# A change to a kernel

A Trainium2 kernel in raw Bass. Each change is traced through the code before it is run; then its result is given, and at the end why.

## The inputs

The reference program's inputs, by name, type and shape:

~~~text
x: float32 [1024, 512]
src: int32 [16384]
dst: int32 [16384]
L0_gnn_Wq: float32 [512, 512]
L0_gnn_bq: float32 [512]
L0_gnn_Wk: float32 [512, 512]
L0_gnn_bk: float32 [512]
L0_gnn_Wv: float32 [512, 512]
L0_gnn_bv: float32 [512]
L0_mix_W_in: float32 [512, 512]
L0_mix_b_in: float32 [512]
L0_mix_W_q: float32 [64, 4]
L0_mix_W_k: float32 [64, 4]
L0_mix_W_v: float32 [64, 64]
L0_mix_W_out: float32 [512, 512]
L0_mix_b_out: float32 [512]
L0_ffn_weight: float32 [512, 512]
L0_ffn_bias: float32 [512]
L1_gnn_Wq: float32 [2, 512, 512]
L1_gnn_bq: float32 [2, 512]
L1_gnn_Wk: float32 [2, 512, 512]
L1_gnn_Wv: float32 [2, 512, 512]
L1_gnn_Wo: float32 [2, 512, 512]
L1_gnn_bo: float32 [2, 512]
L1_gnn_W1: float32 [2, 256, 512]
L1_gnn_b1: float32 [2, 256]
L1_gnn_W2: float32 [2, 512, 256]
L1_gnn_b2: float32 [2, 512]
L1_gnn_g1: float32 [2, 512]
L1_gnn_beta1: float32 [2, 512]
L1_gnn_g2: float32 [2, 512]
L1_gnn_beta2: float32 [2, 512]
L1_gnn_ln_g: float32 [512]
L1_gnn_ln_b: float32 [512]
L1_mix_Wqkv: float32 [512, 1536]
L1_mix_Wout: float32 [512, 512]
L1_mix_bout: float32 [512]
L1_ffn_and_w1: float32 [160, 160]
L1_ffn_and_b1: float32 [160]
L1_ffn_and_w2: float32 [160, 160]
L1_ffn_and_b2: float32 [160]
L1_ffn_or_w1: float32 [160, 160]
L1_ffn_or_b1: float32 [160]
L1_ffn_or_w2: float32 [160, 160]
L1_ffn_or_b2: float32 [160]
L1_ffn_xor_w1: float32 [160, 160]
L1_ffn_xor_b1: float32 [160]
L1_ffn_xor_w2: float32 [160, 160]
L1_ffn_xor_b2: float32 [160]
~~~

## The kernel

This version passes the check below. Parts that the changes do not touch are left out, as marked.

~~~python
import numpy as np
import concourse.bass as bass
from concourse import mybir
from contextlib import ExitStack
N = 1024
D = 512
E = 16384
P = 128
TT = N // P
FC = D // P
EC = E // P
H = 8
DH = D // H
R = 4
L = 2
# ... lines 16 to 19 left out
EPS = 1e-5
NO_EDGE = -1e30
# ... lines 22 to 105 left out
        for step, i in attention_order():
# ... lines 107 to 148 left out
def build(nc, a, out):
# ... lines 150 to 154 left out
    with ctx:
        def sb(name, shape, dt=fp32):
            return ctx.enter_context(nc.sbuf_tensor(name, shape, dt))
        def sem(name):
            return ctx.enter_context(nc.semaphore(name))
        X = sb("X", [P, TT, D])
        xn_at = nc.sbuf_base
        XN = sb("XN", [P, TT, D])
        xt_at = nc.sbuf_base
        XT = sb("XT", [P, FC, N])
# ... lines 165 to 168 left out
        KR = sb("KR", [P, 2, N])
        KS0 = nc.alloc_sbuf_tensor_at("KS0", [P, 2, N], fp32r, offset=ks_at)
        ag_at = nc.sbuf_base
        AG = sb("AG", [P, FC, N])
# ... lines 173 to 178 left out
        SM = sb("SM", [P, 2, N])
# ... lines 180 to 188 left out
        st = sb("st", [P, TT, 6])
        mv = sb("mv", [P, TT, 2])
        rstd = sb("rstd", [P, TT])
# ... lines 192 to 195 left out
        bns = sb("bns", [P, 8])
# ... lines 197 to 199 left out
        ag, kr = flat(AG), flat(KR)
# ... lines 201 to 252 left out
        ucol, wcol, crow = rl[:, 8:12], bns[:, 0:4], bns[:]
# ... lines 254 to 269 left out
        zT = SM[:, 0, :]
        PTr = PT[:, 0:8192].rearrange("p (b e s n) -> p b e s n", b=2, e=2, s=TT)
        SMs = [SM[:, 0, :], SM[:, 1, :], PT[:, 8192:9216], PT[:, 9216:10240]]
        GV = XN
# ... lines 274 to 278 left out
        YS = SM[:].rearrange("p a b -> p (a b)")
# ... lines 280 to 283 left out
        W1r = nc.alloc_sbuf_tensor_at("W1r", [P, 3 * GE], fp32r, offset=qs_at + 4 * 512)
        bits = ag[:, 0:512].rearrange("p (t j n) -> p t j n", t=TT, j=4)
        m16 = ag[:, 512:544].rearrange("p (t j) -> p t j", t=TT)
        i16 = ag[:, 544:560]
        i16m = ag[:, 560:576]
        flags = ag[:, 576:608].rearrange("p (t j) -> p t j", t=TT)
        ysel = ag[:, 608:656].rearrange("p (t r k) -> p t r k", t=TT, r=2)
        pick = ag[:, 656:680].rearrange("p (t k) -> p t k", t=TT)
        res = ag[:, 688:704].rearrange("p (t r) -> p t r", t=TT)
# ... lines 293 to 298 stand in the diff
        w_loaded = [sem(f"w_loaded{s}") for s in range(WSLOTS)]
        row_loaded = [sem(f"row_loaded{s}") for s in range(2)]
        x_loaded = [sem(f"x_loaded{j}") for j in range(4)]
        idx_loaded, cols_loaded, bd_loaded, nib_loaded = (
            sem(n) for n in ("idx_loaded", "cols_loaded", "bd_loaded", "nib_loaded"))
        const_made, bd_cleared, blk_made, i16_made = (
            sem(n) for n in ("const_made", "bd_cleared", "blk_made", "i16_made"))
        pool_link, dve_link = sem("pool_link"), sem("dve_link")
        bounds_made, onehot_ready, onehot_used, mm_bounds = (
            sem(n) for n in ("bounds_made", "onehot_ready", "onehot_used", "minmax_made"))
        sums_made, bnd_made = sem("prefix_sums_made"), sem("bnd_made")
        wqn_loaded, wkn_loaded, bias_rows_loaded, wcol_made, ucol_made = (
            sem(n) for n in ("wqn_loaded", "wkn_loaded", "bias_rows_loaded", "wcol_made", "ucol_made"))
        v_loaded, mixrows_loaded, ones_row_made, x_var, x_std, x_shift_made = (
            sem(n) for n in ("v_loaded", "mixrows_loaded", "ones_row_made", "x_var", "x_std", "x_shift_made"))
        wq_rounded, m_rounded, m0_split, wv_rounded, wv_split, x0_rounded, keys_normed = (
            sem(n) for n in ("wq_rounded", "m_rounded", "m0_split", "wv_rounded", "wv_split", "x0_rounded", "keys_normed"))
        counts_floored, logs_taken, mask_made = sem("counts_floored"), sem("logs_taken"), sem("mask_made")
        negm_made, masked0, probs0 = sem("negm_made"), sem("masked0"), sem("probs0")
        rows_normed, var_ready, std_ready = sem("rows_normed"), sem("var_ready"), sem("std_ready")
        keys_max_ready, keys_exp, queries_shifted, queries_exp, queries_normed = (
            sem(n) for n in ("keys_max_ready", "keys_exp", "queries_shifted", "queries_exp", "queries_normed"))
        x2_var, x2_std, x2_shift_made = (sem(n) for n in ("x2_var", "x2_std", "x2_shift_made"))
        wstat, wsign, wmean, ffn_row = sem("w_sums"), sem("w_signs"), sem("w_mean"), sem("ffn_row_used")
        kneg, kexp, x1_biased = sem("min_ready"), sem("elu_exp"), sem("x1_biased")
        probs, recips, bn_ready, state_ready, act_chunk_ready = (
            sem(n) for n in ("probs", "recips", "bn_ready", "state_ready", "act_chunk_ready"))
        q_rounded, q_split, k_rounded, sel_made = (sem(n) for n in ("q_rounded", "q_split", "k_rounded", "sel_made"))
        v0_rounded, q0_rounded, p0_rounded = (sem(n) for n in ("v0_rounded", "q0_rounded", "p0_rounded"))
        xT_rounded, w_rounded, w_split, x_whole, ffn_made, ffn_added, z_cleared = (
            sem(n) for n in ("xT_rounded", "w_rounded", "w_split", "x_whole", "ffn_made", "ffn_added", "z_cleared"))
# ... lines 330 to 335 stand in the diff
        def evacuated(name, i):
            engine = JOBS[INDEX[(name, i)]][1]
            return {"dve": dve_evacuated, "act": act_evacuated, "dve_xT": xT_evacuated}[engine], EVAC_COUNT[(name, i)]
        def full(eng, name, i):
            eng.wait_ge(psum_full, INDEX[(name, i)] + 1)
            return slot_of(name, i)
        def done(eng, name, i):
            eng.wait_ge(*evacuated(name, i))
# ... lines 344 to 352 left out
        def row_ready(eng, name):
            n = ROWS.index(name)
            eng.wait_ge(row_loaded[n % 2], 16 * (n // 2 + 1))
# ... lines 356 to 367 left out
        for l in range(L):
            LAST_USE.update({f"gv{l}": (f"gv{l}", 3), f"gq{l}": (f"q{l}g", H - 1), f"gk{l}": (f"k{l}g", 3),
                             f"go{l}": (f"wo{l}", 3), f"w12{l}": (f"f{l}", 3)})
        block = ctx.enter_context(nc.Block())
        @block.sync
        def _(sp):
            sp.dma_start(idx_i, a["idx"]).then_inc(idx_loaded, 16)
            def load_row(n):
                sp.dma_start(BC[:, n % 2, :], a["rows"][n:n + 1, :].broadcast_to([P, D])).then_inc(row_loaded[n % 2], 16)
# ... lines 377 to 388 left out
            for j in range(4):
                sp.dma_start(X[:, 2 * j:2 * j + 2, :], x_v[:, 2 * j:2 * j + 2, :]).then_inc(x_loaded[j], 16)
            sp.dma_start(bias_rows, a["brows"].unsqueeze(0).broadcast_to([P, 2, D])).then_inc(bias_rows_loaded, 16)
# ... lines 392 to 403 left out
            sp.wait_ge(psum_full, INDEX[(f"rsum_bc{L - 1}g", H // 2 - 1)] + 1)
# ... lines 405 to 418 left out
            sp.dma_start(b2bc, a["nb2"].broadcast_to([P, 3])).then_inc(nib_loaded, 16)
            sp.wait_ge(stored, 32)
        @block.gpsimd
        def _(pool):
            links = [0]
            def link(ins):
                links[0] += 1
                ins.then_inc(pool_link, 1)
                pool.wait_ge(pool_link, links[0])
# ... lines 428 to 471 left out
            def add_ffn(j):
                xs = X[:, 2 * j:2 * j + 2, :]
                pool.wait_ge(ffn_made, j + 1)
                nc.gpsimd.tensor_tensor(xs, xs, SM[:, j % 2, :].rearrange("p (t d) -> p t d", t=2), ALU.add).then_inc(ffn_added, 1)
            def rest_of_weight(n):
                name = SPLIT_WEIGHTS[n]
                pool.wait_ge(w_rounded, n + 1)
                nc.gpsimd.tensor_tensor(WL[WSLOT[name]][:], wtile(name), ROUNDED[name][:].bitcast(fp32),
                                        ALU.subtract).then_inc(w_split, 1)
# ... lines 481 to 544 left out
        def _(act):
# ... lines 546 to 549 left out
            def take_std(n, c0=0, c1=TT):
                act.wait_ge(var_ready, n)
                nc.scalar.activation(rstd[:, c0:c1], rstd[:, c0:c1], ACT.Sqrt).then_inc(std_ready, 1)
# ... lines 553 to 562 left out
            for at, name in ((0, "mk"), (64, "mq")):
                for e in range(2):
                    dst = bd_flat[e * DH:(e + 1) * DH, at + R * e:at + R * e + 4 * 104].rearrange("p (c x) -> p c x", x=104)[:, :, 0:R]
                    act.dma_start(dst, a[name].unsqueeze(1).broadcast_to([DH, FC, R])).then_inc(bd_loaded, 16)
            for e in range(2):
                act.dma_start(bdv[e * DH:(e + 1) * DH, e * DH:(e + 1) * DH], a["mv"]).then_inc(bd_loaded, 16)
            src = full(act, "wqk", 0)
            nc.scalar.activation(wqkR[:, :, 0:96], src[:, 0:384].rearrange("p (c n) -> p c n", c=FC), ACT.Copy).then_inc(wq_rounded, 1)
            for hf in range(2):
                half = slice(hf * 4, hf * 4 + 4)
                act.wait_ge(x_var, hf + 1)
                nc.scalar.activation(rstd[:, half], rstd[:, half], ACT.Sqrt).then_inc(x_std, 1)
                act.wait_ge(x_shift_made, hf + 1)
                for t in range(hf * 4, hf * 4 + 4):
                    nc.scalar.activation(XN[:, t, :], X[:, t, :], ACT.Identity, bias=xshift[:, t:t + 1],
                                         scale=rstd[:, t:t + 1]).then_inc(rows_normed, 1)
            act.wait_ge(wcol_made, 1)
            nc.scalar.activation(wqkR[:, :, 96], wcol, ACT.Copy).then_inc(wq_rounded, 1)
            for j in range(2):
                src = full(act, "M", j)
                nc.scalar.activation(MR[:, 2 * j:2 * j + 2, :], src.rearrange("p (c n) -> p c n", c=2), ACT.Copy,
                                     scale=float(D) ** -0.5).then_inc(m_rounded, 1)
            for j in range(4):
                src = full(act, "xT0", j).rearrange("p (c n) -> p c n", c=FC)
                nc.scalar.activation(X0R[:, :, 2 * j * P:2 * (j + 1) * P], src, ACT.Copy).then_inc(x0_rounded, 1)
            copy_out(bcol, "b0", 0, lambda s: s[0:97, 0:1])
            act.wait_ge(v_loaded, 16)
            nc.scalar.activation(WVR[:], wv0, ACT.Copy).then_inc(wv_rounded, 1)
            src = full(act, "kq", 0)
            done(act, "b0", 0)
            nc.scalar.activation(kqT, src[0:97, :], ACT.Identity, bias=bcol, scale=1.0).then_inc(act_evacuated, 1)
            act.wait_ge(keys_max_ready, 1)
            nc.scalar.activation(kqT[0:32, :], kqT[0:32, :], ACT.Exp, bias=kmax, scale=1.0, accum_out=ksum).then_inc(keys_exp, 1)
            def round_query(i):
                src = full(act, "q0", i)
                act.wait_ge(ucol_made, 1)
                nc.scalar.activation(Q0R[:, i, :], src, ACT.Identity, bias=ucol[:, i:i + 1],
                                     scale=1.0).then_inc(q0_rounded, 1)
# ... lines 601 to 607 left out
            nc.scalar.activation(kx, src[0:32, 0:D], ACT.Copy, scale=krec).then_inc(act_evacuated, 1)
            copy_out(qsT[0:32, :], "qsT", 0, lambda s: s[0:32, :])
            four32 = lambda s: s[:, 0:128].rearrange("p (c n) -> p c n", c=FC)
            for t in range(TT):
                copy_out(MASK[:, t, :], "counts", t)
                for name, i in BETWEEN[t]:
# ... lines 614 to 619 left out
                    elif name == "v0":
                        src = full(act, "v0", i).rearrange("p (t d) -> p t d", t=2)
                        nc.scalar.activation(V0R[:, 2 * i:2 * i + 2, :], src, ACT.Copy).then_inc(v0_rounded, 1)
# ... lines 623 to 627 left out
            for n in range(TT + LAG0 + 1):
# ... lines 629 to 631 left out
                if n >= 1 and n - 1 < TT:
                    i = n - 1
                    act.wait_ge(masked0, i + 1)
                    nc.scalar.activation(SM[:, i % 2, :], SM[:, i % 2, :], ACT.Exp, bias=nm[:, i:i + 1], scale=-1.0,
                                         accum_out=ls[:, 0, i:i + 1]).then_inc(probs0, 1)
                i = n - LAG0
                if 0 <= i < TT:
# ... lines 639 to 641 left out
                    nc.scalar.activation(P0R[:].rearrange("p s n -> p (s n)"), src, ACT.Copy).then_inc(p0_rounded, 1)
                if n == TT:
                    act.wait_ge(wmean, 1)
                    wf = wtile("ffn")
                    nc.scalar.activation(WL[WSLOT["ffn"]][:], wf, ACT.Sign, bias=tiny[:, 2:3], scale=1.0).then_inc(wsign, 1)
# ... lines 647 to 654 left out
            def normalise_pair(j):
                pair = slice(2 * j, 2 * j + 2)
                act.wait_ge(x2_var, j + 1)
                nc.scalar.activation(rstd[:, pair], rstd[:, pair], ACT.Sqrt).then_inc(x2_std, 1)
                act.wait_ge(x2_shift_made, j + 1)
                for t in (2 * j, 2 * j + 1):
                    nc.scalar.activation(XN[:, t, :], X[:, t, :], ACT.Identity, bias=xshift[:, t:t + 1],
                                         scale=rstd[:, t:t + 1]).then_inc(rows_normed, 1)
            def elu_exp(j):
                act.wait_ge(kneg, j + 1)
                nc.scalar.activation(SM[:, j % 2, :], SM[:, j % 2, :], ACT.Exp).then_inc(kexp, 1)
# ... lines 666 to 682 left out
            for j in range(4):
                act.wait_ge(kneg, j + 5)
                nc.scalar.activation(SM[:, j % 2, :], SM[:, j % 2, :], ACT.Exp).then_inc(kexp, 1)
# ... lines 686 to 688 left out
            for j in range(2):
                src = slot_of("mixM1", j).rearrange("p (t d) -> p t d", t=2)
                nc.scalar.activation(M1R[:, 2 * j:2 * j + 2, :], src, ACT.Copy).then_inc(m1_rounded, 1)
            copy_out(GV[:, 2:4, :], "gv0", 1, lambda s: s.rearrange("p (t d) -> p t d", t=2))
            for j in range(FC):
                done(act, "zb", j)
                nc.scalar.activation(Q1R[:, j, :], QT1[:, j, :], ACT.Copy).then_inc(q1_scaled_rounded, 1)
            copy_out(GV[:, 6:8, :], "gv0", 3, lambda s: s.rearrange("p (t d) -> p t d", t=2))
            for l in range(L):
                for j in (1, 3) if l else ():
                    copy_out(GV[:, 2 * j:2 * j + 2, :], f"gv{l}", j, lambda s: s.rearrange("p (t d) -> p t d", t=2))
                def exp_unit(n):
                    act.wait_ge(*evacuated(f"score{l}g", n))
# ... lines 702 to 704 left out
                    nc.scalar.activation(SMs[n % SMB], SMs[n % SMB], ACT.Exp, bias=nm[:, n % 8:n % 8 + 1], scale=-1.0,
                                         accum_out=ls[:, pair % 2, 2 * t + e:2 * t + e + 1]).then_inc(probs, 1)
# ... lines 707 to 712 left out
                for step, n in attention_order():
                    if step == "q":
# ... lines 715 to 717 left out
                        nc.scalar.activation(QS[:, n % 2, 0, :], QF[:], ACT.Copy).then_inc(q_rounded, 1)
                    elif step == "k":
                        if n >= 2:
                            act.wait_ge(psum_full, INDEX[(f"score{l}g", 16 * n - 17)] + 1)
                        elif n == 1:
                            act.wait_ge(*pt_free)
                        src = full(act, f"k{l}g", n)
                        nc.scalar.activation(KS[n % 2][:, 0, :], src, ACT.Copy).then_inc(k_rounded, 1)
                    elif step == "score" and n >= 1:
                        exp_until(n - 1)
                    elif step == "turn":
                        exp_until(n)
                        if n % 2 == 1:
# ... lines 731 to 749 stand in the diff
                                     scale=sumc[:, 0, t:t + 1]).then_inc(out_summed, 1)
            o_v = out.rearrange("(t p) d -> p t d", p=P)
            act.wait_ge(out_summed, TT)
            act.dma_start(o_v[:, :, 112:D], X[:, :, 112:D]).then_inc(stored, 16)
            copy_out(FT[:, N:2 * N], "fT", 1)
            for i in range(1, 2 * HG, 2):
                src = full(act, "hid", i)
                nc.scalar.activation(HT[0:GU, i // 2, N:2 * N], src[0:GU, :], ACT.Relu).then_inc(act_evacuated, 1)
            copy_out(YS[:, N:2 * N], "y", 1)
            act.wait_ge(nibbles_added, 1)
            act.dma_start(o_v[:, :, 0:112], X[:, :, 0:112]).then_inc(stored, 16)
            act.wait_ge(stored, 32)
        @block.vector
        def _(dve):
            links = [0]
            def link(ins):
                links[0] += 1
                ins.then_inc(dve_link, 1)
                dve.wait_ge(dve_link, links[0])
            rounds = [0]
            def var(n_cols, first=0):
                rounds[0] += 1
                nc.vector.tensor_scalar(rstd[:, first:n_cols], mv[:, first:n_cols, 1], EPS, None, ALU.add).then_inc(var_ready, 1)
            def inverse(n_cols, first=0):
                dve.wait_ge(std_ready, rounds[0])
                link(nc.vector.reciprocal(rstd[:, first:n_cols], rstd[:, first:n_cols]))
            def std(n_cols, first=0):
                var(n_cols, first)
                inverse(n_cols, first)
            def row_stats(t, src):
                link(nc.vector.bn_stats(st[:, t, :], src))
                nc.vector.bn_aggr(mv[:, t, :], st[:, t, :]).then_inc(dve_link, 1)
                links[0] += 1
            def stats_of(sources):
                sums = {}
                for t in range(TT + 1):
                    if t < TT:
                        nc.vector.bn_stats(st[:, t, :], sources(t)).then_inc(dve_link, 1)
                        links[0] += 1
                        sums[t] = links[0]
                    if t >= 1:
                        dve.wait_ge(dve_link, sums[t - 1])
                        nc.vector.bn_aggr(mv[:, t - 1, :], st[:, t - 1, :]).then_inc(dve_link, 1)
                        links[0] += 1
            def normalise(*tiles):
                for t in tiles:
                    nc.vector.tensor_scalar(XN1[:, t, :], X[:, t, :], mv[:, t, 0:1], rstd[:, t:t + 1],
                                            ALU.subtract, ALU.mult).then_inc(rows_normed, 1)
# ... lines 798 to 801 left out
            two = lambda s: s.rearrange("p (t d) -> p t d", t=2)
            def rest_of_xT(n, j):
# ... lines 804 to 806 left out
                nc.vector.tensor_tensor(XTL[:, :, js], src, XTR[:, :, js].bitcast(fp32), ALU.subtract).then_inc(xT_evacuated, 1)
# ... lines 808 to 813 left out
            nc.vector.tensor_reduce(cmin, drow_f, AX.X, ALU.min)
            link(nc.vector.tensor_reduce(cmax, drow_f, AX.X, ALU.max))
            nc.vector.tensor_copy(cm8[:, 0:8], cmin.broadcast_to([P, 8]))
            nc.vector.tensor_copy(cm8[:, 8:16], cmax.broadcast_to([P, 8])).then_inc(mm_bounds, 1)
# ... lines 818 to 821 left out
            dve.wait_ge(*evacuated("bounds", 0))
# ... lines 823 to 833 left out
            dve.wait_ge(*evacuated("before", 0))
# ... lines 835 to 844 left out
            for hf in range(2):
# ... lines 846 to 850 left out
                nc.vector.tensor_scalar(rstd[:, half], mv[:, half, 1], EPS, None, ALU.add).then_inc(x_var, 1)
# ... lines 852 to 856 left out
            nc.vector.tensor_tensor(wqkL[:, :, 0:96], src[:, 0:384].rearrange("p (c n) -> p c n", c=FC),
                                    wqkR[:, :, 0:96].bitcast(fp32), ALU.subtract).then_inc(dve_evacuated, 1)
# ... lines 859 to 867 left out
            nc.vector.tensor_tensor(wqkL[:, :, 96], wcol, wqkR[:, :, 96].bitcast(fp32), ALU.subtract).then_inc(wcol_made, 1)
            for j in range(2):
                src = full(dve, "M", j).rearrange("p (c n) -> p c n", c=2)
                dve.wait_ge(m_rounded, j + 1)
                nc.vector.scalar_tensor_tensor(ML[:, 2 * j:2 * j + 2, :], src, float(D) ** -0.5,
                                               MR[:, 2 * j:2 * j + 2, :].bitcast(fp32), ALU.mult, ALU.subtract).then_inc(dve_evacuated, 1)
            for j in range(4):
# ... lines 875 to 877 left out
                nc.vector.tensor_tensor(X0L[:, :, js], src, X0R[:, :, js].bitcast(fp32), ALU.subtract).then_inc(dve_evacuated, 1)
            def between(name, i):
                if name == "v0":
                    src = two(full(dve, "v0", i))
                    dve.wait_ge(v0_rounded, i + 1)
                    nc.vector.tensor_tensor(V0L[:, 2 * i:2 * i + 2, :], src, V0R[:, 2 * i:2 * i + 2, :].bitcast(fp32),
                                            ALU.subtract).then_inc(dve_evacuated, 1)
                elif name == "q0":
                    src = full(dve, "q0", i)
                    dve.wait_ge(q0_rounded, i + 1)
                    nc.vector.scalar_tensor_tensor(Q0L[:, i, :], src, ucol[:, i:i + 1], Q0R[:, i, :].bitcast(fp32),
                                                   ALU.add, ALU.subtract).then_inc(dve_evacuated, 1)
# ... lines 890 to 893 left out
                elif name == "mixout":
                    src = two(full(dve, "mixout", i))
                    nc.vector.tensor_tensor(X[:, 2 * i:2 * i + 2, :], src, X[:, 2 * i:2 * i + 2, :], ALU.add).then_inc(dve_evacuated, 1)
# ... lines 897 to 904 left out
            nc.vector.tensor_tensor(WVL[:], wv0, WVR[:].bitcast(fp32), ALU.subtract).then_inc(wv_split, 1)
            done(dve, "kq", 0)
            nc.vector.tensor_reduce(kmax, kqT[0:32, :], AX.X, ALU.max, negate=True).then_inc(keys_max_ready, 1)
# ... lines 908 to 913 left out
            nc.vector.tensor_tensor(q4, l4, qm.rearrange("p (t h) -> p t h", t=TT).unsqueeze(3).broadcast_to([P, TT, H, R]),
                                    ALU.subtract).then_inc(queries_shifted, 1)
# ... lines 916 to 944 left out
            for n in range(TT + LAG0 + 1):
                if n == 6:
# ... lines 947 to 949 left out
                    nc.vector.tensor_reduce(tiny[:, 1:2], wfl, AX.X, ALU.add, apply_absolute_value=True).then_inc(wstat, 1)
# ... lines 951 to 954 left out
                if n < TT:
# ... lines 956 to 958 left out
                    else:
                        dve.wait_ge(*evacuated("adjT", 7))
                    nc.vector.scalar_tensor_tensor(SM[:, n % 2, :], src, crow[:, n:n + 1], adj0[:, n, :],
                                                   ALU.add, ALU.mult).then_inc(dve_evacuated, 1)
                    dve.wait_ge(*evacuated("score0", n))
                    dve.wait_ge(negm_made, n + 1)
                    nc.vector.tensor_tensor_reduce(out=SM[:, n % 2, :], in0=SM[:, n % 2, :], in1=negm[:, n % 2, :],
                                                   scale=-1.0, scalar=3e38, op0=ALU.add, op1=ALU.min,
                                                   accum_out=nm[:, n:n + 1]).then_inc(masked0, 1)
                i = n - LAG0
                if 0 <= i < TT:
                    src = full(dve, "turn0", i)
                    dve.wait_ge(p0_rounded, i + 1)
                    nc.vector.tensor_tensor(P0L[:].rearrange("p s n -> p (s n)"), src,
                                            P0R[:].rearrange("p s n -> p (s n)").bitcast(fp32), ALU.subtract).then_inc(dve_evacuated, 1)
# ... lines 974 to 977 left out
                if i >= 0:
# ... lines 979 to 983 left out
                    dve.wait_ge(*evacuated("attn0", i))
                    row_stats(i, X[:, i, :])
                    dve.wait_ge(dve_link, links[0])
# ... lines 987 to 999 left out
            def ffn_stats(j):
# ... lines 1001 to 1004 left out
                dve.wait_ge(dve_link, links[0])
                nc.vector.tensor_scalar(rstd[:, pair], mv[:, pair, 1], EPS, None, ALU.add).then_inc(x2_var, 1)
                dve.wait_ge(x2_std, j + 1)
                link(nc.vector.reciprocal(rstd[:, pair], rstd[:, pair]))
                nc.vector.scalar_tensor_tensor(xshift[:, pair], mv[:, pair, 0], -1.0, rstd[:, pair],
                                               ALU.mult, ALU.mult).then_inc(x2_shift_made, 1)
            def ffn_out(j):
                y = two(SM[:, j % 2, :])
                src = two(full(dve, "ffn", j))
                if j == 0:
                    dve.wait_ge(*evacuated("wsum", 0))
# ... lines 1016 to 1018 left out
                dve.wait_ge(*evacuated("ffn", j))
                link(nc.vector.tensor_scalar(y, y, -1.0, 1.0, ALU.max, ALU.min))
                link(nc.vector.tensor_scalar(y, y, 7.0, MAGIC, ALU.mult, ALU.add))
                nc.vector.tensor_scalar(y, y, MAGIC, 1.0 / 7.0, ALU.subtract, ALU.mult).then_inc(ffn_made, 1)
            def elu1(dst, name, j, n):
                src = full(dve, name, j)
                nc.vector.tensor_scalar(SM[:, n % 2, :], src, 0.0, None, ALU.min).then_inc(kneg, 1)
                dve.wait_ge(kexp, n + 1)
                nc.vector.scalar_tensor_tensor(dst, src, 0.0, SM[:, n % 2, :], ALU.max, ALU.add).then_inc(dve_evacuated, 1)
# ... lines 1028 to 1047 left out
            blk4 = blk.unsqueeze(1).broadcast_to([P, FC, P])
# ... lines 1049 to 1055 left out
            for j in range(2):
                src = two(full(dve, "mixM1", j))
                dve.wait_ge(m1_rounded, j + 1)
                nc.vector.tensor_tensor(M1L[:, 2 * j:2 * j + 2, :], src, M1R[:, 2 * j:2 * j + 2, :].bitcast(fp32),
                                        ALU.subtract).then_inc(dve_evacuated, 1)
# ... lines 1061 to 1064 left out
            copy_out(GV[:, 0:2, :], "gv0", 0, two)
            for j in range(4):
                src = full(dve, "zb", j)
                nc.vector.tensor_tensor(QT1[:, j, :], QT1[:, j, :], src, ALU.mult).then_inc(dve_evacuated, 1)
            for j in range(4):
                dve.wait_ge(q1_scaled_rounded, j + 1)
                nc.vector.tensor_tensor(Q1L[:, j, :], QT1[:, j, :], Q1R[:, j, :].bitcast(fp32), ALU.subtract).then_inc(q1_scaled_split, 1)
            copy_out(GV[:, 4:6, :], "gv0", 2, two)
            dve.wait_ge(x1_biased, TT)
# ... lines 1074 to 1080 stand in the diff
                                                   ALU.add, ALU.add).then_inc(dve_evacuated, 1)
                    done(dve, name, c)
                    nc.vector.bn_stats(st[:, 2 * c, :], XT[:, c, 0:D])
# ... lines 1084 to 1092 stand in the diff
                link(nc.vector.tensor_tensor(shift, mv[:, c0:c1, 0], scale, ALU.mult))
                nc.vector.tensor_tensor(shift, col(be)[:, c0:c1], shift, ALU.subtract).then_inc(bn_ready, 1)
# ... lines 1095 to 1101 stand in the diff
            for l in range(L):
                if l:
                    for j in (0, 2):
                        copy_out(GV[:, 2 * j:2 * j + 2, :], f"gv{l}", j, two)
                for step, n in attention_order():
                    if step == "q":
                        if n or l:
                            dve.wait_ge(q_rounded, H * l + n)
                            dve.wait_ge(q_split, H * l + n)
# ... lines 1111 to 1113 left out
                    elif step == "k":
                        src = full(dve, f"k{l}g", n)
                        dve.wait_ge(k_rounded, H // 2 * l + n + 1)
                        nc.vector.tensor_tensor(KS[n % 2][:, 1, :], src, KS[n % 2][:, 0, :].bitcast(fp32),
                                                ALU.subtract).then_inc(dve_evacuated, 1)
                    elif step == "score":
# ... lines 1120 to 1124 left out
                        nc.vector.tensor_tensor_reduce(out=SMs[n % SMB], in0=src, in1=MASK[:, unit(n)[2], :],
                                                       scale=-1.0, scalar=-0.1 * NO_EDGE, op0=ALU.add, op1=ALU.min,
                                                       accum_out=nm[:, n % 8:n % 8 + 1]).then_inc(dve_evacuated, 1)
                    elif step == "turn":
                        if n % 2 == 0:
                            turned(dve, copy_out, l, n)
                    elif step == "rsum":
# ... lines 1132 to 1137 left out
                        nc.vector.tensor_tensor(rT[32:48, :], src[0:16, 0:P], rT[0:16, :].bitcast(fp32),
                                                ALU.subtract).then_inc(dve_evacuated, 1)
                    elif step == "rsum_bc":
                        done(dve, f"agg{l}g", 4 * n + 3)
                        src = full(dve, f"rsum_bc{l}g", n)
                        nc.vector.tensor_tensor(AG[:, n, :], AG[:, n, :], src, ALU.mult).then_inc(dve_evacuated, 1)
                    if step == "turn" and n % 16 == 15:
                        dve.wait_ge(probs, UNITS * l + n + 1)
                        if n > 16 or l:
# ... lines 1147 to 1170 stand in the diff
                    if t % 2 == 0:
# ... lines 1172 to 1208 stand in the diff
            link(nc.vector.tensor_scalar(b0, m16, 0.0, None, ALU.is_lt))
            nc.vector.scalar_tensor_tensor(F6[:, :, :, 0], m16[:, :, 0:2], 16.0, b0[:, :, 0:2], ALU.add, ALU.mult)
            nc.vector.scalar_tensor_tensor(F6[:, :, :, 1], m16[:, :, 2:4], 16.0, b0[:, :, 2:4], ALU.add, ALU.mult)
            for r in range(2):
                nc.vector.tensor_copy(F6[:, :, r, 2:4], XN[:, :, 2:4])
                last = nc.vector.tensor_copy(F6[:, :, r, 4:5], XN[:, :, 1:2])
            link(last)
            f6 = F6.rearrange("p t r j -> p (t r) j")
            nc.vector.tensor_copy(Fr[:, :, 64:70], f6)
# ... lines 1218 to 1224 stand in the diff
            nc.vector.tensor_tensor(act_on.unsqueeze(2), pick[:, :, 2:3], flags[:, :, 3:4], ALU.max)
            link(nc.vector.tensor_scalar(pick[:, :, 2:3], pick[:, :, 2:3], 0.5, None, ALU.is_lt))
            link(nc.vector.tensor_tensor(act_on.unsqueeze(2), act_on.unsqueeze(2), flags[:, :, 0:1], ALU.mult))
            for i in range(0, 2 * HG, 2):
                src = full(dve, "hid", i)
                nc.vector.tensor_scalar(HT[0:GU, i // 2, 0:N], src[0:GU, :], 0.0, None, ALU.max).then_inc(dve_evacuated, 1)
            copy_out(YS[:, 0:N], "y", 0)
            ykf = yk.rearrange("p t r k -> p (t r) k")
            for j in range(2):
                src = full(dve, "yT", j)
                nc.vector.tensor_reduce(ykf[:, j * TT:(j + 1) * TT, :],
                                        src.rearrange("p (n g k) -> p n k g", n=TT, g=HG)[:, :, 0:3, :],
                                        AX.X, ALU.add).then_inc(dve_evacuated, 1)
            dve.wait_ge(nib_loaded, 16 * NIB_LOADS)
            done(dve, "yT", 1)
            link(nc.vector.tensor_tensor(ykf, ykf, b2bc.unsqueeze(1).broadcast_to([P, 2 * TT, 3]), ALU.add))
# ... lines 1241 to 1244 left out
            link(nc.vector.tensor_reduce(resf, ysel.rearrange("p t r k -> p (t r) k"), AX.X, ALU.add))
            link(nc.vector.tensor_scalar(resf, resf, 0.0, 15.0, ALU.max, ALU.min))
            link(nc.vector.tensor_scalar(resf, resf, MAGIC, MAGIC, ALU.add, ALU.subtract))
            onef = oneh.rearrange("p t r n -> p (t r) n")
            link(nc.vector.tensor_tensor(onef, resf.unsqueeze(2).broadcast_to([P, 2 * TT, 16]),
                                         i16.unsqueeze(1).broadcast_to([P, 2 * TT, 16]), ALU.is_equal))
            onet = oneh.rearrange("p t r n -> p t (r n)")
            link(nc.vector.scalar_tensor_tensor(onet, onet, 2.0, act_on.unsqueeze(2).broadcast_to([P, TT, 32]),
                                                ALU.mult, ALU.mult))
            dve.wait_ge(out_summed, TT)
            nc.vector.tensor_tensor(X[:, :, 80:112], X[:, :, 80:112], onet, ALU.add).then_inc(nibbles_added, 1)
        @block.tensor
        def _(pe):
            waited = {}
            def wait(s, v):
                if waited.get(id(s), 0) < v:
                    pe.wait_ge(s, v)
                    waited[id(s)] = v
            def begin(name, i):
                j = INDEX[(name, i)]
                if j >= 4:
                    wait(*evacuated(*JOBS[j - 4][0]))
                return slot_of(name, i)
            def need(name, *idx):
                for i in idx:
                    wait(*evacuated(name, i))
# ... lines 1271 to 1319 left out
            def split_weight(name):
                wait(w_split, SPLIT_WEIGHTS.index(name) + 1)
# ... lines 1322 to 1338 left out
            def mixer_step(name, i):
# ... lines 1340 to 1372 left out
                elif name == "kq":
                    need("wqk", 0)
                    wait(wcol_made, 2)
# ... lines 1376 to 1469 left out
            for n in range(TT + LAG0 + 1):
# ... lines 1471 to 1483 left out
                if 0 <= i < TT:
                    slot = begin("turn0", i)
                    pe.wait_ge(probs0, i + 1)
                    for s in range(TT):
                        last = turn(slot[:, s * P:(s + 1) * P], SM[:, i % 2, s * P:(s + 1) * P])
# ... lines 1489 to 1497 left out
            for name, j in AFTER_ATTN0:
                if name in ("xT1", "xT2"):
                    xT(int(name[-1]), j)
                elif name == "ffn":
                    wait(wsign, 1)
# ... lines 1503 to 1539 left out
                end(halves(slot, lambda k: selh[:, c, :], lambda k: zT, 1))
            split_token_major("gv0", *split_weight("gv0"), jobs=(2, 3))
            need("mixM1", 0, 1)
            wait(q1_scaled_split, 4)
            for j in range(4):
                slot = begin("mixout1", j)
                for hf in range(2):
                    ts = slice((2 * j + hf) * P, (2 * j + hf + 1) * P)
                    last = parts(slot[:, hf * D:(hf + 1) * D], lambda k: (Q1R[:, k, ts], Q1L[:, k, ts]),
# ... lines 1549 to 1558 stand in the diff
                        head = 2 * (g // 4) + e
                        last = mm(slot[e * DH:(e + 1) * DH, 0:2 * P], GV[:, s, head * DH:(head + 1) * DH],
                                  PTr[:, g % 2, e, s, :], s == 0, s == TT - 1)
                return last
            def both_heads(l, n):
                pair, _, t = unit(n)
                b = n // 8
                wait(q_rounded, H * l + b + 1)
                wait(q_split, H * l + b + 1)
                need(f"k{l}g", pair)
                slots = [slot_of(f"score{l}g", n + e) for e in range(2)]
                for hf in range(2):
                    hs = slice(hf * D, (hf + 1) * D)
                    for i, (qp, kp) in enumerate(((0, 0), (0, 1), (1, 0))):
                        for e in range(2):
                            own = slice(e * DH, (e + 1) * DH)
                            last = mm(slots[e][:, hs], QS[own, b % 2, qp, t % 4 * P:(t % 4 + 1) * P],
                                      KS[pair % 2][own, kp, hs], i == 0, i == 2)
# ... lines 1577 to 1585 left out
            for l in range(L):
                if l:
                    w_ready(pe, f"gv{l}")
                    token_major(f"gv{l}", wtile(f"gv{l}"), XT, ready=lambda k: state(2 * l, k))
                w_ready(pe, f"gq{l}")
                wait(x_whole, 4)
                for step, n in attention_order():
                    slot = begin(f"{step}{l}g", n)
                    if step == "q":
                        pair, hf = n // 2, n % 2
                        w = wtile(f"gq{l}")
                        for k in range(FC):
                            last = mm(slot[:, 0:D], w[:, k, pair * P:(pair + 1) * P], XT[:, k, hf * D:(hf + 1) * D],
                                      k == 0, k == FC - 1)
                        end(last)
                    elif step == "k":
# ... lines 1602 to 1604 left out
                        end(halves(slot, lambda k: w[:, k, n * P:(n + 1) * P], lambda k: XT[:, k, :], FC))
                    elif step == "score":
                        if n % 2 == 1:
                            both_heads(l, n - 1)
                    elif step == "turn":
                        wait(probs, UNITS * l + n + 1)
# ... lines 1611 to 1613 left out
                    elif step == "rsum":
                        wait(recips, H // 2 * l + n + 1)
                        end(turn(slot[0:16, 0:P], rl[:]))
                        if n == H // 2 - 1:
                            w_ready(pe, f"go{l}")
                            wo_slot = begin(f"wo{l}", 0)
                            project(wo_slot, l, (0, 1))
                    elif step == "rsum_bc":
                        need(f"rsum{l}g", n)
                        wait(sel_made, 1)
# ... lines 1624 to 1685 left out
    src, dst = g["src"].reshape(EC, P), g["dst"].reshape(EC, P)
# ... lines 1687 to 1725 left out
~~~

## The check

Each version is built for the chip and then run in the instruction-level simulator with its race detector on. The run must end, and the outputs must be finite and agree with the reference within bounds. A version can fail by a data race, a semaphore race, a deadlock, NaN or inf, wrong values, a read of memory that it has not written, or a refusal by the build. The simulator fills memory that was never written with NaN and refuses most reads of bytes that still belong to an earlier tile.

## Change 1, to the kernel above

~~~diff
--- before.py
+++ after.py
@@ -293,6 +293,8 @@
         act_on = ag[:, 704:712]
         oneh = ag[:, 768:1024].rearrange("p (t r n) -> p t r n", t=TT, r=2)
         sumc = ag[:, 1024:1040].rearrange("p (c t) -> p c t", c=2)
+        ysum, neg_mean, ysq = (ag[:, 1040 + 8 * n:1048 + 8 * n] for n in range(3))
+        squares, bit_cols = ag[:, 3072:3584], ag[:, 2560:3072].rearrange("p (t n) -> p t n", t=TT)
         yk = ag[:, 2048:2096].rearrange("p (t r k) -> p t r k", t=TT, r=2)
         psum_full, dve_evacuated, act_evacuated, xT_evacuated = (
             sem(n) for n in ("psum_full", "dve_evacuated", "act_evacuated", "xT_evacuated"))
@@ -330,6 +332,7 @@
         m1_rounded, q1_scaled_rounded, q1_scaled_split = (
             sem(n) for n in ("m1_rounded", "q1_scaled_rounded", "q1_scaled_split"))
         hid_ready, stored = sem("features_ready"), sem("stored")
+        y_summed, mean_taken, y_squared = sem("y_summed"), sem("mean_taken"), sem("y_squared")
         shift_added, out_summed, nibbles_added, hid_cleared, w1_split, sum_ready = (
             sem(n) for n in ("shift_added", "out_summed", "nibbles_added", "hid_cleared", "w1_split", "sum_coefficients_ready"))
         slot_of = lambda name, i: psum[:, INDEX[(name, i)] % 4, :]
@@ -731,19 +734,30 @@
                             turned(act, copy_out, l, n)
                     elif step == "agg":
                         copy_out(AG[:, n // 4, n % 4 * 256:(n % 4 + 1) * 256], f"agg{l}g", n, lambda s: s[:, 0:256])
-                def bn_third_chunk(n):
-                    take_std(2 * n + 3, 0, FC - 1)
+                def bn_chunk(n, c):
                     act.wait_ge(bn_ready, 2 * n + 1)
-                    nc.scalar.activation(XT[:, 2, :], XT[:, 2, :], ACT.Identity, bias=bns[:, 6:7],
-                                         scale=bns[:, 2:3]).then_inc(act_chunk_ready, 1)
-                    take_std(2 * n + 4, FC - 1, FC)
-                bn_third_chunk(2 * l)
+                    nc.scalar.activation(XT[:, c, :], XT[:, c, :], ACT.Identity, bias=bns[:, 4 + c:5 + c],
+                                         scale=bns[:, c:c + 1]).then_inc(act_chunk_ready, 1)
+                take_std(4 * l + 3, 0, FC - 1)
+                bn_chunk(2 * l, 2)
+                take_std(4 * l + 4, FC - 1, FC)
                 for c in range(2):
                     src = full(act, f"h{l}", c)
                     nc.scalar.activation(KR[:, c, :], src, ACT.Relu, bias=col(f"gb1{l}", c), scale=1.0).then_inc(act_evacuated, 1)
-                bn_third_chunk(2 * l + 1)
-            take_std(3 + 4 * L)
-            take_std(4 + 4 * L)
+                take_std(4 * l + 5, 0, FC - 1)
+                bn_chunk(2 * l + 1, 0)
+                bn_chunk(2 * l + 1, 1)
+                take_std(4 * l + 6, FC - 1, FC)
+                bn_chunk(2 * l + 1, 2)
+            take_std(3 + 4 * L, 0, TT // 2)
+            take_std(4 + 4 * L, TT // 2, TT)
+            for t in range(TT - 1):
+                act.wait_ge(y_summed, t + 1)
+                nc.scalar.activation(neg_mean[:, t:t + 1], ysum[:, t:t + 1], ACT.Copy, scale=-1.0 / D).then_inc(mean_taken, 1)
+                act.wait_ge(mean_taken, t + 1)
+                nc.scalar.activation(squares, X[:, t, :], ACT.Square, bias=neg_mean[:, t:t + 1], scale=1.0,
+                                     accum_out=ysq[:, t:t + 1]).then_inc(y_squared, 1)
+            take_std(5 + 4 * L)
             act.wait_ge(sum_ready, 1)
             for t in range(TT):
                 nc.scalar.activation(X[:, t, :], X[:, t, :], ACT.Identity, bias=sumc[:, 1, t:t + 1],
@@ -1074,7 +1088,7 @@
             for j in range(4):
                 src = two(full(dve, "mixout1", j))
                 nc.vector.tensor_tensor(X[:, 2 * j:2 * j + 2, :], src, X[:, 2 * j:2 * j + 2, :], ALU.add).then_inc(dve_evacuated, 1)
-            def branch_and_norm(name, bias, g, be):
+            def branch_and_norm(name, bias, g, be, own):
                 for c in range(FC):
                     src = full(dve, name, c)
                     nc.vector.scalar_tensor_tensor(XT[:, c, :], src, col(bias, c), XT[:, c, :],
@@ -1084,9 +1098,9 @@
                     link(nc.vector.bn_stats(st[:, 2 * c + 1, :], XT[:, c, D:N]))
                     link(nc.vector.bn_aggr(mv[:, c, :], st[:, 2 * c:2 * c + 2, :]))
                     if c == FC - 2:
-                        batchnorm(g, be, 0, FC - 1)
-                batchnorm(g, be, FC - 1, FC)
-            def batchnorm(g, be, c0, c1):
+                        batchnorm(g, be, 0, FC - 1, own)
+                batchnorm(g, be, FC - 1, FC, own)
+            def batchnorm(g, be, c0, c1, own):
                 std(c1, c0)
                 scale, shift = bns[:, c0:c1], bns[:, FC + c0:FC + c1]
                 link(nc.vector.tensor_tensor(scale, rstd[:, c0:c1], col(g)[:, c0:c1], ALU.mult))
@@ -1095,7 +1109,7 @@
                 bn_rounds[0] += 1
                 dve.wait_ge(bn_ready, bn_rounds[0])
                 for c in range(c0, c1):
-                    if c != FC - 2:
+                    if c in own:
                         nc.vector.tensor_scalar(XT[:, c, :], XT[:, c, :], bns[:, c:c + 1], bns[:, 4 + c:5 + c],
                                                 ALU.mult, ALU.add).then_inc(state_ready, 1)
             bn_rounds = [0]
@@ -1147,24 +1161,32 @@
                             dve.wait_ge(psum_full, INDEX[(f"rsum{l}g", n // 16 - 1) if n > 16 else ("rsum0g", H // 2 - 1)] + 1)
                         link(nc.vector.tensor_scalar(rl[:], ls[:, n // 16 % 2, :], 1e-16, None, ALU.add))
                         nc.vector.reciprocal(rl[:], rl[:]).then_inc(recips, 1)
-                branch_and_norm(f"wo{l}", f"gbo{l}", f"g1{l}", f"be1{l}")
-                dve.wait_ge(act_chunk_ready, 2 * l + 1)
-                branch_and_norm(f"f{l}", f"gb2{l}", f"g2{l}", f"be2{l}")
-            stats_of(lambda t: two(full(dve, "gT", t // 2) if t % 2 == 0 else slot_of("gT", t // 2))[:, t % 2, :])
-            dve.wait_ge(dve_link, links[0])
-            std(TT)
-            row_ready(dve, "L1_gnn_ln_g")
-            dve.wait_ge(shift_added, TT)
+                branch_and_norm(f"wo{l}", f"gbo{l}", f"g1{l}", f"be1{l}", (0, 1, 3))
+                dve.wait_ge(act_chunk_ready, 4 * l + 1)
+                branch_and_norm(f"f{l}", f"gb2{l}", f"g2{l}", f"be2{l}", (3,))
             made = {}
             def step(key, ins):
                 ins.then_inc(dve_link, 1)
                 links[0] += 1
                 made[key] = links[0]
-            for n in range(TT + 3):
+            for t in range(TT + 1):
+                if t < TT:
+                    src = full(dve, "gT", t // 2) if t % 2 == 0 else slot_of("gT", t // 2)
+                    step(("stats", t), nc.vector.bn_stats(st[:, t, :], two(src)[:, t % 2, :]))
+                if t >= 1:
+                    dve.wait_ge(dve_link, made["stats", t - 1])
+                    step(("moments", t - 1), nc.vector.bn_aggr(mv[:, t - 1, :], st[:, t - 1, :]))
+                if t == TT // 2 + 1:
+                    dve.wait_ge(dve_link, made["moments", TT // 2 - 1])
+                    var(TT // 2)
+            dve.wait_ge(dve_link, made["moments", TT - 1])
+            var(TT, TT // 2)
+            row_ready(dve, "L1_gnn_ln_g")
+            for n in range(TT + 1):
                 t = n
                 if t < TT:
                     if t >= 2:
-                        dve.wait_ge(dve_link, made["sum", t - 2])
+                        dve.wait_ge(y_summed, t - 1)
                     src = two(slot_of("gT", t // 2))[:, t % 2, :]
                     ins = nc.vector.scalar_tensor_tensor(SM[:, t % 2, 0:D], src, mv[:, t, 0:1], row("L1_gnn_ln_g"),
                                                          ALU.subtract, ALU.mult)
@@ -1172,37 +1194,44 @@
                         step(("scaled", t), ins)
                     else:
                         ins.then_inc(dve_evacuated, 1)
+                if n == 0:
+                    continue
+                if n == 1:
+                    inverse(TT)
+                    dve.wait_ge(shift_added, TT)
                 t = n - 1
-                if 0 <= t < TT:
-                    if t % 2 == 0:
-                        dve.wait_ge(dve_link, made["scaled", t])
-                    else:
-                        dve.wait_ge(*evacuated("gT", t // 2))
-                    step(("sum", t), nc.vector.scalar_tensor_tensor(X[:, t, :], SM[:, t % 2, 0:D], rstd[:, t:t + 1],
-                                                                     X[:, t, :], ALU.mult, ALU.add))
-                t = n - 2
-                if 0 <= t < TT:
-                    dve.wait_ge(dve_link, made["sum", t])
-                    step(("stats", t), nc.vector.bn_stats(st[:, t, :], X[:, t, :]))
-                t = n - 3
-                if 0 <= t < TT:
-                    dve.wait_ge(dve_link, made["stats", t])
-                    step(("moments", t), nc.vector.bn_aggr(mv[:, t, :], st[:, t, :]))
-            dve.wait_ge(dve_link, links[0])
-            std(TT)
-            for t in range(TT):
-                last = nc.vector.tensor_scalar(XN[:, t, 0:80], X[:, t, 0:80], mv[:, t, 0:1], rstd[:, t:t + 1],
-                                               ALU.subtract, ALU.mult)
-            link(last)
+                if t % 2 == 0:
+                    dve.wait_ge(dve_link, made["scaled", t])
+                else:
+                    dve.wait_ge(*evacuated("gT", t // 2))
+                if t < TT - 1:
+                    nc.vector.scalar_tensor_tensor(X[:, t, :], SM[:, t % 2, 0:D], rstd[:, t:t + 1], X[:, t, :], ALU.mult, ALU.add,
+                                                   accum_out=ysum[:, t:t + 1]).then_inc(y_summed, 1)
+                else:
+                    nc.vector.scalar_tensor_tensor(X[:, t, :], SM[:, t % 2, 0:D], rstd[:, t:t + 1], X[:, t, :],
+                                                   ALU.mult, ALU.add).then_inc(y_summed, 1)
+            dve.wait_ge(y_summed, TT)
+            link(nc.vector.bn_stats(st[:, TT - 1, :], X[:, TT - 1, :]))
+            link(nc.vector.bn_aggr(mv[:, TT - 1, :], st[:, TT - 1, :]))
+            nc.vector.tensor_scalar(neg_mean[:, TT - 1:TT], mv[:, TT - 1, 0:1], -1.0, None, ALU.mult)
+            step("last_moments", nc.vector.tensor_scalar(rstd[:, TT - 1:TT], mv[:, TT - 1, 1:2], EPS, None, ALU.add))
+            dve.wait_ge(y_squared, TT - 1)
+            nc.vector.tensor_scalar(rstd[:, 0:TT - 1], ysq[:, 0:TT - 1], 1.0 / D, EPS, ALU.mult, ALU.add).then_inc(var_ready, 1)
+            rounds[0] += 1
+            dve.wait_ge(dve_link, made["last_moments"])
+            step("centred", nc.vector.tensor_tensor(XN[:, :, 0:80], X[:, :, 0:80],
+                                                    neg_mean.unsqueeze(2).broadcast_to([P, TT, 80]), ALU.add))
+            inverse(TT)
             nc.vector.tensor_scalar(sumc[:, 0, :], rstd[:], 1.0, None, ALU.add)
-            nc.vector.scalar_tensor_tensor(sumc[:, 1, :], mv[:, :, 0], -1.0, rstd[:], ALU.mult, ALU.mult).then_inc(sum_ready, 1)
+            nc.vector.tensor_tensor(sumc[:, 1, :], neg_mean, rstd[:], ALU.mult).then_inc(sum_ready, 1)
+            link(nc.vector.tensor_tensor(bit_cols, XN[:, :, 16:80], rstd[:].unsqueeze(2).broadcast_to([P, TT, 64]), ALU.mult))
             dve.wait_ge(i16_made, 2)
             dve.wait_ge(hid_cleared, 1)
-            nc.vector.tensor_scalar(flags[:, :, 0:1], XN[:, :, 0:1], 0.5, None, ALU.is_ge)
-            nc.vector.tensor_scalar(flags[:, :, 1:4], XN[:, :, 1:4], 0.5, None, ALU.is_gt)
-            link(nc.vector.tensor_scalar(bits, XN[:, :, 16:80].rearrange("p t (j n) -> p t j n", j=4), 0.5, None, ALU.is_gt))
             bf = bits.rearrange("p t j n -> p (t j) n")
-            link(nc.vector.tensor_tensor(bf, bf, i16m.unsqueeze(1).broadcast_to([P, TT * 4, 16]), ALU.mult))
+            link(nc.vector.scalar_tensor_tensor(bf, bit_cols.rearrange("p t (j n) -> p (t j) n", j=4), 0.5,
+                                                i16m.unsqueeze(1).broadcast_to([P, TT * 4, 16]), ALU.is_gt, ALU.mult))
+            step("flag_cols", nc.vector.tensor_tensor(XN[:, :, 0:4], XN[:, :, 0:4],
+                                                      rstd[:].unsqueeze(2).broadcast_to([P, TT, 4]), ALU.mult))
             mf = m16.rearrange("p t j -> p (t j)")
             link(nc.vector.tensor_reduce(mf, bf, AX.X, ALU.min))
             b0 = bits[:, :, 0, 0:4]
@@ -1218,7 +1247,10 @@
             link(nc.vector.tensor_copy(Fr[:, :, 0:6], f6))
             nc.vector.tensor_tensor(Fr[:, :, 32:38], f6, Fr[:, :, 0:6].bitcast(fp32), ALU.subtract)
             nc.vector.tensor_tensor(Fr[:, :, 96:102], f6, Fr[:, :, 0:6].bitcast(fp32), ALU.subtract).then_inc(hid_ready, 1)
+            nc.vector.tensor_scalar(flags[:, :, 0:1], XN[:, :, 0:1], 0.5, None, ALU.is_ge)
+            nc.vector.tensor_scalar(flags[:, :, 1:4], XN[:, :, 1:4], 0.5, None, ALU.is_gt)
             copy_out(FT[:, 0:N], "fT", 0)
+            dve.wait_ge(*evacuated("fT", 0))
             nc.vector.tensor_copy(pick[:, :, 0:1], flags[:, :, 1:2])
             nc.vector.scalar_tensor_tensor(pick[:, :, 1:2], flags[:, :, 1:2], 0.5, flags[:, :, 2:3], ALU.is_lt, ALU.mult)
             link(nc.vector.tensor_tensor(pick[:, :, 2:3], flags[:, :, 1:2], flags[:, :, 2:3], ALU.max))
@@ -1549,10 +1581,15 @@
                                  lambda k: (M1R[:, k, :], M1L[:, k, :]), FC)
                 end(last)
             def state(n, c):
-                if c == FC - 2:
-                    wait(act_chunk_ready, n)
+                l, after_ffn = (n - 1) // 2, n % 2 == 0
+                if after_ffn and c < FC - 1:
+                    wait(act_chunk_ready, 4 * l + 2 + c)
+                elif after_ffn:
+                    wait(state_ready, 4 * l + 4)
+                elif c == FC - 2:
+                    wait(act_chunk_ready, 4 * l + 1)
                 else:
-                    wait(state_ready, 3 * n - 2 + min(c, 2))
+                    wait(state_ready, 4 * l + 1 + min(c, 2))
             def aggregate(slot, l, g):
                 for s in range(TT):
                     for e in range(2):
~~~

### Trace

1. The hunks, in order.
- Names: `ysum`, `neg_mean`, `ysq` at ag columns 1040–1063; `squares` at 3072–3583; `bit_cols` at 2560–3071.
- Semaphores `y_summed`, `mean_taken`, `y_squared`.
- ACT: `bn_third_chunk` becomes `bn_chunk`, and ACT now scales chunks 0, 1, 2 of the second norm. The tail gets two half `take_std`, a mean/square loop over seven tiles and a third `take_std`.
- DVE: an `own` argument; waits at `4 * l + 1`; gT statistics inlined; sums with `accum_out`; centred columns; flags moved behind `hid_ready`.
- PE: `state(n, c)` has new thresholds.

2. Are the normalisation counts right? Per layer, `own` of `(0, 1, 3)` then `(3,)` gives `state_ready` 3+1 = 4. ACT gives `act_chunk_ready` 1+3 = 4. For n=1: c=0, 1, 3 wait `state_ready` 1, 2, 3 and c=2 waits `act_chunk_ready` 1. For n=2: c=0..2 wait 2, 3, 4 and c=3 waits `state_ready` 4. For n=3, l=1: 5, 6, 7 and act 5. For n=4: act 6, 7, 8 and state 8, which are the totals. All agree.

3. Do the `var_ready` numbers meet? The earlier code used `take_std(2n+3)` and `2n+4` with n=2l and 2l+1, so 3, 4, 5, 6 for l=0; the new lines give the same. `bn_chunk(2l+1, c)` waits `bn_ready` 4l+3, which is the second norm's first round. In that round the DVE loop finds no c of 0..2 in `(3,)` and goes on to chunk 3. Its `std` needs `take_std(4 * l + 6, ...)`, which ACT reaches after chunks 0 and 1; those need only `bn_ready` 4l+3. No cycle.

4. Does ACT writing XT chunk 0 race with anyone? DVE wrote and read it, with links before `bn_ready`. PE's `h` matmuls read XT before `f`. MATMULs complete in program order per the Trainium skill's TensorE page, and DVE had `full(dve, name, c)` for f before raising `bn_ready`. The next DVE access to XT[:, 0..2] is `wo` of the next layer, after PE passed `state(2l, k)` for gv and signalled psum. The same chain protects `bns[:, 0:3]` and `bns[:, 4:7]` from being overwritten while ACT reads them. Within a layer, `dve.wait_ge(act_chunk_ready, 4 * l + 1)` holds the second norm. Of `bns` and rstd the chunk 3 round touches only `bns` 3 and 7 and rstd column 3, disjoint from ACT's chunk 2.

5. The gT statistics. t=0 writes st[0]; t=1 writes st[1], waits made["stats", 0], aggregates mv[0]. At t=5, after moments 4, the wait on moments 3 precedes `var(TT // 2)`, round 11, columns 0–3. After t=8 the wait on moments 7 precedes `var(TT, TT // 2)`, round 12, columns 4–7. ACT takes 11 on 0:4 and 12 on 4:8. `inverse(TT)` waits `std_ready` 12, so both halves are square-rooted. All four gT slots stay unevacuated until the next loop; the removed `stats_of` also read all four first, so PE is not starved newly.

6. The sums loop, n=0: scaled(0) into SM slot 0, then `continue`. n=1: scaled(1) raises `dve_evacuated`, then `inverse` and `shift_added`, then the sum for t=0 after made["scaled", 0]. n=2: `y_summed` ≥ 1 before SM slot 0 is rewritten, which is sum 0. n=7: `y_summed` ≥ 6, sum 5, freeing slot 1. n=8: sum 7 after `evacuated("gT", 3)`. Removed waits: `made["sum", ...]` is replaced by `y_summed`; the moved `shift_added` wait still precedes the first X access here.

7. ACT's loop, t=0: `y_summed` 1 covers `ysum[0]` and X[:, 0]; the mean is written, `mean_taken` 1 waited, then Square reads it as bias. Is `squares` overwritten unordered? Square t+1 waits `mean_taken` t+2, carried by an instruction queued behind Square t; the Trainium skill's PSUM page calls the ScalarE queue strict FIFO, which by itself is issue order. The passing code already lets one final link stand for several same-engine instructions, as `link(last)` after the F6 copies. Last trip t=6 needs `y_summed` 7; `y_squared` ends at 7 = TT-1.

8. Tile 7: bn_stats and bn_aggr are linked after `y_summed` 8, then `neg_mean[7]` and rstd[7] are written from mv[7]. Could rstd[0:7] be overwritten before its last reader? Every sum is complete at `y_summed` 8. `var_ready` becomes 13 on the write following the rstd[7] write, and `take_std(5 + 4 * L)` takes 13 over 0:8. The rstd[7] write is earlier on DVE, again the last-increment convention. `rounds[0] += 1` gives 13, matching `inverse(TT)`.

9. "centred" reads `neg_mean` 0..6 from ACT after `y_squared` 7, and column 7 after made["last_moments"], queued behind its write. `inverse` then links at a dve_link count above "centred", so `bit_cols` reads finished XN and rstd. `sum_ready` follows that link, so ACT's in-place rewrite of X cannot precede the centred read. `sumc[:, 0, :]` precedes the increment in queue.

10. Arithmetic: (X−mean)·rstd for columns 0–3 and 16–79; F6 takes columns 1–3 only, and columns 4–15 have no printed reader. ysq/D + EPS is the variance about the mean. `sumc[1]` = −mean·rstd, as before. `ALU.is_gt` then mult by `i16m` equals the two old steps; shapes are [P, 32, 16] on all three operands.

11. "flag_cols" has no wait of its own, but `link(nc.vector.tensor_reduce(mf, ...))` waits on the next count before F6 copies XN. Flags, now later, read XN in place after several links. Their first printed reader, `pick`, follows `dve.wait_ge(*evacuated("fT", 0))`, an increment queued after both flag writes.

12. Memory: all new views lie within AG's 4096 columns; 1040 begins where `sumc` ends, and `yk` ends at 2096. Where FT, Fr, F6 and HT lie is left out, so overlap with 2560–3583 cannot be decided. Operands are fp32 in SBUF, partition 0, legal for DVE and ACT. The Trainium skill does not say what `accum_out` does on this three-operand form; a sum of the output is the reading the code needs, and no printed line contradicts it.

13. No fault follows from the printed lines. The riskiest new access is the read of ACT's `neg_mean` in "centred", closed by `dve.wait_ge(y_squared, TT - 1)`; the remaining doubt is the hidden layout of AG and the accumulator form. The forecast is that the version passes.

Verdict before the run: it passes the check (chance of passing: 79 in 100).

### Result

The version passed the check. It also gave the right result on a Trainium2 chip.

## Why change 1 passed

A near version failed with a data race:

~~~text
RaceCondition: Single-core race (core 0)
READ(AG) without proper synchronization with prior op WRITE(AG) which is DVE instruction #1095, but this READ is only synchronized with DVE instructions through #1094.
Prior Instruction I-3807 : DVE TensorScalarPtr wait:S[dve_link]>=187 out=[dt.float32@AG_set+1055:[[4096, 128], [1, 1]]] in=[dt.float32@mv_set+14:[[16, 128], [1, 1]], -1] op0=AluOpType.mult reverse0=False op1=AluOpType.bypass reverse1=False apply_transpose=False is_tensor_scalar_addr=False is_scalar_tensor_tensor=False is_tensor_tensor_scan=False negate_second_output=False 
[cut]
~~~

From that version to this one:

~~~diff
--- before.py
+++ after.py
@@ -1215,8 +1215,9 @@
             link(nc.vector.bn_aggr(mv[:, TT - 1, :], st[:, TT - 1, :]))
             nc.vector.tensor_scalar(neg_mean[:, TT - 1:TT], mv[:, TT - 1, 0:1], -1.0, None, ALU.mult)
-            nc.vector.tensor_scalar(rstd[:, TT - 1:TT], mv[:, TT - 1, 1:2], EPS, None, ALU.add)
+            step("last_moments", nc.vector.tensor_scalar(rstd[:, TT - 1:TT], mv[:, TT - 1, 1:2], EPS, None, ALU.add))
             dve.wait_ge(y_squared, TT - 1)
             nc.vector.tensor_scalar(rstd[:, 0:TT - 1], ysq[:, 0:TT - 1], 1.0 / D, EPS, ALU.mult, ALU.add).then_inc(var_ready, 1)
             rounds[0] += 1
+            dve.wait_ge(dve_link, made["last_moments"])
             step("centred", nc.vector.tensor_tensor(XN[:, :, 0:80], X[:, :, 0:80],
                                                     neg_mean.unsqueeze(2).broadcast_to([P, TT, 80]), ALU.add))
~~~

The place that decides is `step("centred", ...)`, which reads all eight columns of `neg_mean`. Columns 0 to 6 come from ACT and are covered by `dve.wait_ge(y_squared, TT - 1)`. Column 7 comes from DVE itself, in the `tensor_scalar` on `neg_mean[:, TT - 1:TT]`, which has no increment of its own.

The near version's message names that write: AG offset 1055 is 1048 + 7, the last column of `neg_mean`. It says the read is synchronized only through DVE #1094, while the write is #1095. The reading instruction is cut off, but the only other printed reader of that column, the `sumc[:, 1, :]` product, comes after the link in `inverse(TT)`, so the reader is "centred".

The passing version puts an increment on the next DVE instruction, `step("last_moments", ...)`, and adds `dve.wait_ge(dve_link, made["last_moments"])` before "centred". That increment is queued behind #1095, and the checker takes it as covering #1095, as the pass shows.

The deciding rule shows in the message: on DVE a same-engine read after a write needs a wait or an explicit drain, and the Trainium skill's VectorE page agrees that such a read is not safe by itself. That page also measures that one intervening DVE operation removes the stale read. Two stand between here, so harm on a chip from the near version is not established (not run).

The trace in hindsight. The forecast was right. Step 9 decided it: it gave `neg_mean` columns 0 to 6 to `y_squared` 7 and column 7 to `made["last_moments"]`, "queued behind its write", the increment and wait that the near version lacked. Steps 7 and 8 leaned on a later increment standing for earlier instructions of the same engine, taken from `link(last)`; the pass bears this out for the checker. Step 12 left open the hidden layout of AG and took the meaning of `accum_out` on the three-operand form as a reading of the code; the simulator's pass and the right result on the chip settle both for this kernel.

To carry over. When a change has one DVE instruction read a vector whose columns were written by two engines, check a wait for each writer, the reader's own engine included (where an explicit drain serves too), and that the awaited increment sits on the last write or on a compute instruction queued behind it.
